# A change to a kernel

A Trainium2 kernel in raw Bass. Each change is traced through the code before it is run; then its result is given, and at the end why.

## The inputs

From the reference program:

~~~python
kernel_name = 'mk_decoder_preln_d1_seqx_r4_97a3f2'
~~~

The reference program's inputs, by name, type and shape:

~~~text
x: float32 [32, 112, 256]
ctx_1024: float32 [32, 375, 256]
L0_attn_wq: float32 [256, 8, 128]
L0_attn_wk: float32 [256, 8, 128]
L0_attn_wv: float32 [256, 8, 128]
L0_attn_wo: float32 [8, 128, 256]
L0_ffn_w1: float32 [1024, 256]
L0_ffn_b1: float32 [1024]
L0_ffn_w2: float32 [256, 1024]
L0_ffn_b2: float32 [256]
~~~

## The kernel

This version passes the check below. Parts that the changes do not touch are left out, as marked.

~~~python
from contextlib import ExitStack
from typing import Any, NamedTuple
import numpy as np
import concourse.bass as bass
from concourse import mybir
F32 = mybir.dt.float32
F16 = mybir.dt.float16
F32R = mybir.dt.float32r
BF16 = mybir.dt.bfloat16
I16 = mybir.dt.int16
ACT = mybir.ActivationFunctionType
ALU = mybir.AluOpType
AX_X = mybir.AxisListType.X
P = 128
BANK = 512
SLOTS = 4
UNROLL = 4
LN_EPS, RMS_EPS = 1e-5, 1e-6
QK_SCALE = 1.0 / 128.0
QK_LIFT = 32.0
GELU_C0 = float(np.sqrt(2.0 / np.pi))
GELU_C1 = GELU_C0 * 0.044715
ACT_FRAC, W_FRAC = 16.0, 64.0
Q_MIN, Q_MAX = -128.0, 127.0
ROTARY_BASE = 2500
class Batch(NamedTuple):
    base: Any
    off: int
    def plus(self, d):
        return Batch(self.base, self.off + d)
    def inside(self, total):
        return not isinstance(self.base, int) or 0 <= self.base + self.off < total
    def has(self, d):
        return not isinstance(self.base, int) or self.base + self.off - d >= 0
FIRST, SECOND, THIRD = Batch(0, -1), Batch(0, 0), Batch(0, 1)
def done(j):
    return j.base + j.off + 1
def half(j, n):
    return (j.base + j.off) * 2 + n + 1
def landed(j):
    return j.base * (16 // SLOTS) + 16 * (j.off // SLOTS) + 16
def decoder_layer(nc, x, ctx_rows, ctx_cols, wq, wk, wv, wo, w1_cols, b1, w2_cols, b2, tables, out):
    B, T, M = x.shape
    S = ctx_rows.shape[1]
    _, H, D = wq.shape
    HD = H * D
    F = b1.shape[0]
    MC = M // P
    FC = F // P
    SC = 3
    SP = S // SC
    HH = H // 2
    HALF = D // 2
    VW = D + 1
    OH = BANK // VW
    assert S == SC * SP and D == P and HH * T <= BANK and SP <= P and B % UNROLL == 0 and UNROLL % SLOTS == 0
    with ExitStack() as stack:
        def sb(name, shape, dt=F32):
            return stack.enter_context(nc.sbuf_tensor(name, shape, dt))
        def sem(name):
            return stack.enter_context(nc.semaphore(name))
        ident = sb("ident", [P, P])
# ... lines 63 to 99 left out
        xn1 = sb("xn1", [T, M])
        xnT_hi = sb("xnT_hi", [P, MC, T], F32R)
        xnT_lo = sb("xnT_lo", [P, MC, T], F32R)
        sq = sb("sq", [T, 2, HD])
        turn_c = sb("turn_c", [T, 2, HD])
        turn_s = sb("turn_s", [T, 2, HD])
# ... lines 106 to 114 stand in the diff
        oT_lo = sb("oT_lo", [P, H, T], F32R)
        x2 = sb("x2", [T, 2, M])
        xn2 = sb("xn2", [T, M])
        xn2T = sb("xn2T", [P, MC, T])
        ctxT = sb("ctxT", [P, 2, MC, S])
        h_sq = sb("h_sq", [SP, SC * T])
# ... lines 121 to 125 left out
        x3b = sb("x3b", [T, M])
        xq_int = sb("xq_int", [T, M], I16)
        xq = sb("xq", [T, M], BF16)
        xqT = sb("xqT", [P, MC, T], BF16)
        f_int = sb("f_int", [P, FC * T], I16)
        f_q = sb("f_q", [P, FC, T], BF16)
        y_all = sb("y_out", [P, SLOTS, M])
        y_out = y_all[0:T]
        w1_int = sb("w1_int", [P, FC * M], I16)
        w2_int = y_all[:, :, :].rearrange("p a m -> p (a m)").bitcast(I16)
# ... lines 136 to 142 stand in the diff
        oT_ps = psum[:, 2:4, 0:HH * T]
        y_ps = bank(6, M)[0:T]
        xn2T_ps = bank(6, MC * T)
        h_ps = bank(7, SC * T)[0:SP]
# ... lines 147 to 153 stand in the diff
        qkv_in = [sem(f"w{n}{c}_in") for n in "qkv" for c in range(MC)]
        x_landed = [sem(f"x_landed{s}") for s in range(SLOTS)]
        ctx_landed = [sem(f"ctx_landed{s}") for s in range(SLOTS)]
        ctxT_landed = [sem(f"ctxT_landed{s}") for s in range(SLOTS)]
        out_stored = [sem(f"out_stored{s}") for s in range(SLOTS)]
        ident_b_done, const_done, w_hi_done, w_lo_done, wo_done = map(sem, (
# ... lines 160 to 172 stand in the diff
        mv_done = [sem(f"mv_done{n}") for n in range(3)]
        ve_done = [sem(f"ve_done{n}") for n in range(3)]
# ... lines 175 to 182 stand in the diff
            "g_hi_done", "g_lo_done", "ctx_hi_done", "ctx_lo_done"))
        x3b_done, xq_int_done, xq_done, f_q_done, out_done = map(sem, (
# ... lines 185 to 191 stand in the diff
            for i in (FIRST, SECOND, THIRD):
                body(i)
            for n in range(2, UNROLL):
                body(Batch(0, n))
            with eng.Fori(1, end // UNROLL) as turn:
                base = eng.snap(turn * UNROLL)
                for u in range(UNROLL):
                    body(Batch(base, u))
            for n in range(end, B + 3):
                body(Batch(0, n))
        block = stack.enter_context(nc.Block())
        @block.sync
        def _(sp):
            def load_x(j):
                sp.dma_start(x_in[:, j.off % SLOTS, :], x_at(j)).then_inc(x_landed[j.off % SLOTS], 16)
            def load_ctx(j):
                sp.dma_start(ctx_in[:, j.off % 2], ctx_at(j)).then_inc(ctx_landed[j.off % SLOTS], 16)
            def load_ctxT(j):
                sp.dma_start(ctxT[:, j.off % 2], ctx_cols[bass.ds(j.base + j.off, 1)].rearrange(
                    "o (c p) s -> (o p) c s", p=P)).then_inc(ctxT_landed[j.off % SLOTS], 16)
# ... lines 212 to 216 left out
            sp.dma_start(ident[:, :], tables[0:P, 0:P]).then_inc(ident_in, 16)
# ... lines 218 to 222 left out
            sp.dma_start(cos_t[:, :], tables[P:P + T, 0:D]).then_inc(table_in, 16)
            sp.dma_start(sin_t[:, :], tables[P + T:P + 2 * T, 0:D]).then_inc(table_in, 16)
            sp.dma_start(b1_raw[:, :], b1.rearrange("(p c) -> p c", c=FC)).then_inc(b_in, 16)
            sp.dma_start(b2_raw[:, :], b2.rearrange("(o f) -> o f", o=1).broadcast_to([T, M])).then_inc(b_in, 16)
            load_ctx(Batch(0, 0))
            load_ctxT(Batch(0, 0))
            sp.wait_ge(w_lo_done, 3 * MC)
            sp.dma_start(w1_raw, w1_cols).then_inc(w1_in, 16)
            sp.dma_start(w2_raw, w2_cols).then_inc(w2_in, 16)
            sp.dma_start(wo_raw, wo.rearrange("h d m -> d h m")).then_inc(wo_in, 16)
            for n in range(1, SLOTS):
                if n > 1:
                    load_x(Batch(0, n))
# ... lines 236 to 243 stand in the diff
                                 y_out[:, d.off % SLOTS, :]).then_inc(out_stored[d.off % SLOTS], 16)
                nxt = c.plus(2)
                if c.inside(B) and nxt.inside(B):
                    sp.wait_ge(ctx_lo_done, done(c))
                    load_ctx(nxt)
# ... lines 249 to 258 stand in the diff
        def _(pool):
            pool.memset(nhalf[:, :], -0.5).then_inc(const_done, 1)
            pool.memset(ln_eps[:, :], LN_EPS).then_inc(const_done, 1)
            pool.memset(rms_eps[:, :], RMS_EPS / QK_LIFT ** 2).then_inc(const_done, 1)
            pool.memset(v_sb[:, :, D:VW], 1.0).then_inc(const_done, 1)
            pool.memset(pool_cell[:, :], 0.0).then_inc(const_done, 1)
            pool.wait_ge(const_done, 5)
            def carry_wait():
                pool.tensor_tensor(pool_cell[:, :], pool_cell[:, :], pool_cell[:, :], ALU.mult)
# ... lines 268 to 273 left out
            def rms_root(w, j):
                pool.wait_ge(qk_summed[w], done(j))
                pool.tensor_tensor(ms[:, w, :], ss[:, w, :], rms_eps[:, :], ALU.add).then_inc(qk_ms_done[w], 1)
                pool.wait_ge(qk_ms_done[w], done(j))
                pool.tensor_tensor(rms[:, w, :], ms[:, w, :], nhalf[:, 0:H], ALU.pow).then_inc(qk_rms_done[w], 1)
            def split_ctx(j):
                pool.wait_ge(ctx_hi_done, done(j))
                pool.tensor_tensor(ctx_lo[:, :, :], ctx_in[:, j.off % 2], ctx_hi[:, :, :].bitcast(F32),
                                   ALU.subtract).then_inc(ctx_lo_done, 1)
# ... lines 283 to 285 left out
            def mask_later_keys(j):
                pool.wait_ge(exp_done, done(j))
                carry_wait()
                p = p_sb.rearrange("k (h t) -> k h t", h=H)
                pool.affine_select(out=p, in_=p, compare_op=ALU.is_ge, fill=0.0, base=0,
                                   pattern=[[0, H], [1, T]], channel_multiplier=-1).then_inc(p_done, 1)
            def body(i):
                a, b, c, d, n, m = i, i.plus(-1), i.plus(-2), i.plus(-3), i.plus(1), i.plus(2)
                A, B_, C, D_, N, M_ = (j.inside(B) for j in (a, b, c, d, n, m))
                if i is FIRST:
                    root(0, n)
                if B_ and not A:
# ... lines 298 to 307 stand in the diff
                    rms_root(1, a)
                if C:
                    add_b2(c)
                if B_:
                    root(1, b)
                if M_:
                    root(0, m)
            iterations(pool, body)
        @block.vector
        def _(dve):
# ... lines 318 to 369 left out
            def normalise_x2(j):
                dve.wait_ge(rstd_done[1], done(j))
                dve.tensor_scalar(xn2[:, :], x2[:, j.off % 2, :], mv[1][:, 0:1], rstd[1][:, 0:1],
                                  ALU.subtract, ALU.mult).then_inc(xn2_done, 1)
            def sum_squares(w, j, hs=slice(0, H)):
                dve.wait_ge(qk_squared[w], done(j))
                return dve.tensor_reduce(ss[:, w, hs], heads(sq[:, w, :])[:, hs, :], AX_X, ALU.add)
            def heads(ap):
                return ap.rearrange("t (h d) -> t h d", h=H)
            def turn_cos(w, j):
                dve.wait_ge(qk_squared[w], done(j))
                dve.tensor_tensor(turn_c[:, w, :].rearrange("t (b h d) -> t b h d", b=2, d=D),
                                  (q_ps, k_ps)[w].rearrange("t b (h d) -> t b h d", d=D),
                                  cos_t[:, :].unsqueeze(1).unsqueeze(1).broadcast_to([T, 2, HH, D]),
                                  ALU.mult).then_inc(cos_done[w], 1)
            def turn_sin(w, j):
                halves = (q_ps, k_ps)[w].rearrange("t b (h two f) -> t (b h) two f", two=2, f=HALF)[:, :, ::-1, :]
                table = sin_t[:, :].rearrange("t (two f) -> t two f", two=2).unsqueeze(1).broadcast_to([T, H, 2, HALF])
                dve.tensor_tensor(turn_s[:, w, :].rearrange("t (h two f) -> t h two f", two=2, f=HALF),
                                  halves, table, ALU.mult).then_inc(sin_done[w], 1)
            def turn(w, j):
# ... lines 391 to 401 stand in the diff
                                         op0=ALU.add, op1=ALU.mult).then_inc(h_u_done, 1)
            def gelu_outer(j):
                dve.wait_ge(tanh_done, done(j))
                dve.scalar_tensor_tensor(out=g[:, :], in0=h_t[:, :], scalar=1.0,
                                         in1=h_ps, op0=ALU.add, op1=ALU.mult).then_inc(g_done, 1)
            def invert_sums(j):
                dve.wait_ge(o_ready, done(j))
                full = H // OH
                rest = H - full * OH
                for ps, hs, nb in ((o_ps[:, 0:full, :], slice(0, full * OH), full),
                                   (o_ps[:, full:full + 1, 0:rest * VW], slice(full * OH, H), 1)):
                    dve.reciprocal(rden[:, hs].rearrange("t (b h) -> t b h", b=nb).unsqueeze(3),
                                   ps.rearrange("t b (h e) -> t b h e", e=VW)[:, :, :, D:VW]).then_inc(rden_done, 1)
            def split_g(j):
                dve.wait_ge(g_hi_done, done(j))
                dve.tensor_tensor(g_lo[:, :, :].rearrange("s c t -> s (c t)"), g[:, :],
                                  g_hi[:, :, :].rearrange("s c t -> s (c t)").bitcast(F32),
                                  ALU.subtract).then_inc(g_lo_done, 1)
            def residual_ctx(j):
                dve.wait_ge(ctxout_ready, done(j))
                dve.scalar_tensor_tensor(out=x3[:, :], in0=ctx_ps, scalar=0.5, in1=x2[:, j.off % 2, :],
                                         op0=ALU.mult, op1=ALU.add).then_inc(x3_done, 1)
                dve.wait_ge(x3_done, done(j))
                layer_stats((2, x3[:, :], j))
            def quantise_x3(j):
                dve.wait_ge(rstd_done[2], done(j))
                dve.tensor_scalar(xq_int[:, :], x3[:, :], mv[2][:, 0:1], rstd[2][:, 0:1],
# ... lines 429 to 439 stand in the diff
                dve.tensor_tensor(oT_lo[:, hs, :].rearrange("p h t -> p (h t)"), oT_ps[:, n, :],
                                  oT_hi[:, hs, :].rearrange("p h t -> p (h t)").bitcast(F32),
                                  ALU.subtract).then_inc(oT_lo_done, 1)
            def clip_hidden(j):
                for n in range(2):
                    dve.wait_ge(f_int_done, half(j, n))
# ... lines 446 to 448 left out
            def residual_attention(j):
                dve.wait_ge(y_ready, done(j))
                dve.tensor_tensor(x2[:, j.off % 2, :], y_ps, x_in[:, j.off % SLOTS, :], ALU.add).then_inc(x2_done, 1)
            def residual_out(j):
                dve.wait_ge(f2_ready, done(j))
                dve.wait_ge(x3b_done, done(j))
                if j.has(SLOTS):
                    dve.wait_ge(out_stored[j.off % SLOTS], landed(j.plus(-SLOTS)))
                dve.scalar_tensor_tensor(out=y_out[:, j.off % SLOTS, :], in0=f2_ps, scalar=1.0 / (ACT_FRAC * W_FRAC),
                                         in1=x3b[:, :], op0=ALU.mult, op1=ALU.add).then_inc(out_done, 1)
            def body(i):
                a, b, c, d, n, m = i, i.plus(-1), i.plus(-2), i.plus(-3), i.plus(1), i.plus(2)
                A, B_, C, D_, N, M_ = (j.inside(B) for j in (a, b, c, d, n, m))
                if i is FIRST:
# ... lines 463 to 469 left out
                    dve.tensor_copy(ident_b[:, :], ident[:, :]).then_inc(ident_b_done, 1)
# ... lines 471 to 473 left out
                if i is SECOND:
                    normalise_x(n)
                    dve.wait_ge(table_in, 32)
                    turn_cos(0, a)
                    turn_sin(0, a)
                    sum_squares(0, a).then_inc(q_summed, 1)
                    split_xnT(n)
                    turn(0, a)
                    sum_squares(1, a).then_inc(k_summed, 1)
# ... lines 483 to 500 stand in the diff
                    layer_stats(x_rows(n))
                    clip_weights(1)
                    fixed_biases()
                if D_:
                    residual_out(d)
# ... lines 506 to 548 stand in the diff
                    wait_x(m)
                if B_:
                    dve.wait_ge(x2_done, done(b))
                if B_ or M_:
                    layer_stats(*([x2_rows(b)] if B_ else []), *([x_rows(m)] if M_ else []))
                if C:
                    clip_hidden(c)
            iterations(dve, body)
        @block.scalar
        def _(act):
            def copy(dst, src):
                return act.activation(dst, src, ACT.Copy)
            def split_projections():
                split_xnT(Batch(0, 0))
                for n in range(3):
                    for c in range(MC):
                        act.wait_ge(qkv_in[n * MC + c], 16)
                        copy(wqkv_hi[:, c, n, :], w_raw[:, c, n, :]).then_inc(w_hi_done, 1)
            def round_weights(n):
                act.wait_ge((w1_in, w2_in)[n], 16)
                act.activation((w1_int[:, :], w2_int)[n], (w1_raw, w2_raw)[n], ACT.Copy,
                               scale=W_FRAC).then_inc(w_int_done, 1)
# ... lines 571 to 580 stand in the diff
                               ACT.Square, scale=1.0 / (D ** 0.5 * QK_LIFT)).then_inc(qk_squared[w], 1)
            def copy_xn2T(j):
                act.wait_ge(xn2T_ready, done(j))
                copy(xn2T[:, :, :].rearrange("p c t -> p (c t)"), xn2T_ps).then_inc(xn2T_copied, 1)
            def softmax_exp(j):
                act.wait_ge(s_ready, done(j))
                act.activation(p_sb[:, :].rearrange("k (b n) -> k b n", b=2), s_ps, ACT.Exp,
                               scale=QK_SCALE / QK_LIFT ** 2).then_inc(exp_done, 1)
            def square_h(j):
                act.wait_ge(h_ready, done(j))
                act.activation(h_sq[:, :], h_ps, ACT.Square, scale=GELU_C1 ** 0.5).then_inc(h_squared, 1)
# ... lines 592 to 594 left out
            def split_g(j):
                act.wait_ge(g_done, done(j))
                copy(g_hi[:, :, :].rearrange("s c t -> s (c t)"), g[:, :]).then_inc(g_hi_done, 1)
            def split_ctx(j):
                act.wait_ge(ctx_landed[j.off % SLOTS], landed(j))
                if j.has(1):
                    act.wait_ge(ctxout_ready, done(j.plus(-1)))
                copy(ctx_hi[:, :, :], ctx_in[:, j.off % 2]).then_inc(ctx_hi_done, 1)
            def copy_v(n, j):
                act.wait_ge(v_ready, half(j, n))
                copy(v_sb[:, n * HH:(n + 1) * HH, 0:D],
                     v_ps[:, n, :].rearrange("t (h d) -> t h d", d=D)).then_inc(v_copied, 1)
            def split_oT(n, j):
                act.wait_ge(oT_ready, half(j, n))
                copy(oT_hi[:, n * HH:(n + 1) * HH, :].rearrange("p h t -> p (h t)"),
                     oT_ps[:, n, :]).then_inc(oT_hi_done, 1)
            def normalise_o(n, j):
                act.wait_ge(rden_done, 2 * done(j))
                for h in range(n * HH, (n + 1) * HH):
# ... lines 614 to 628 stand in the diff
            def hidden(j):
                for c in range(FC):
                    if c % (FC // 2) == 0:
                        act.wait_ge(f_ready, half(j, c // (FC // 2)))
                    last = act.activation(f_int[:, c * T:(c + 1) * T],
                                          f_ps[:, c // (FC // 2), (c % (FC // 2)) * T:(c % (FC // 2) + 1) * T],
                                          ACT.Relu, bias=b1_col[:, c:c + 1], scale=1.0 / W_FRAC)
                    if c % (FC // 2) == FC // 2 - 1:
                        last.then_inc(f_int_done, 1)
            def split_xnT(j):
                act.wait_ge(xnT_ready, done(j))
                copy(xnT_hi[:, :, :].rearrange("p c t -> p (c t)"), xnT_ps).then_inc(xnT_hi_done, 1)
            def body(i):
                a, b, c, d, n, m = i, i.plus(-1), i.plus(-2), i.plus(-3), i.plus(1), i.plus(2)
                A, B_, C, D_, N, M_ = (j.inside(B) for j in (a, b, c, d, n, m))
                if i is FIRST:
                    split_projections()
                    return
                if i is SECOND:
                    square_qk(0, a)
                    square_qk(1, a)
                    copy_v(0, a)
# ... lines 651 to 689 stand in the diff
                    split_xnT(n)
# ... lines 691 to 698 stand in the diff
                    hidden(c)
            iterations(act, body)
        @block.tensor
        def _(pe):
            def split_products(dst, pairs, first=True, last=True):
                terms = [(lh, rh) for l, r in pairs for lh, rh in ((l[0], r[0]), (l[0], r[1]), (l[1], r[0]))]
                for k, (lh, rh) in enumerate(terms):
                    product = pe.matmul(dst, lh, rh, start=first and k == 0, stop=last and k == len(terms) - 1)
                return product
            def project(w, j, ps, ready, only=None):
                for group in ([only] if only is not None else range(HD // BANK),):
                    for c in range(MC):
                        if i_first(j):
                            pe.wait_ge(w_lo_done, w * MC + c + 1)
                        for left, rights in ((xnT_hi, (wqkv_hi, wqkv_lo)), (xnT_lo, (wqkv_hi,))):
                            for n in group:
                                for right in rights:
                                    last = pe.matmul(ps[:, n, :], left[:, c, :], right[:, c, w, n * BANK:(n + 1) * BANK],
# ... lines 717 to 735 stand in the diff
                pe.wait_ge(v_copied, half(j, 1))
                for h in range(H):
                    at = (h % OH) * VW
                    last = pe.matmul(o_ps[:, h // OH, at:at + VW], p_sb[:, h * T:(h + 1) * T], v_sb[:, h, :],
                                     start=h % OH == 0, stop=h % OH == OH - 1 or h == H - 1, skip_group_check=True)
                last.then_inc(o_ready, 1)
            def transpose_o(n, j):
                pe.wait_ge(on_done, half(j, n))
                for h in range(n * HH, (n + 1) * HH):
                    last = pe.transpose(oT_ps[:, n, (h % HH) * T:(h % HH + 1) * T],
                                        on[:, h * D:(h + 1) * D], ident[0:T, 0:T])
                last.then_inc(oT_ready, 1)
            def project_out(heads, j):
                for h in heads:
                    if h % HH == 0:
                        if i_first(j):
                            pe.wait_ge(wo_done, 2 + h // HH)
                        pe.wait_ge(oT_lo_done, half(j, h // HH))
                    last = split_products(y_ps, [((oT_hi[:, h, :], oT_lo[:, h, :]), (wo_hi[:, h, :], wo_lo[:, h, :]))],
# ... lines 755 to 759 left out
            def transpose_rows(dst, src, ready):
                for c in range(MC):
                    last = pe.transpose(dst[:, c * T:(c + 1) * T], src[:, c * P:(c + 1) * P], ident[0:T, 0:T])
                last.then_inc(ready, 1)
            def ctx_hidden(j):
                pe.wait_ge(xn2T_copied, done(j))
                pe.wait_ge(ctxT_landed[j.off % SLOTS], landed(j))
                for c in range(SC):
                    for m in range(MC):
                        last = pe.matmul(h_ps[:, c * T:(c + 1) * T], ctxT[:, j.off % 2, m, c * SP:(c + 1) * SP], xn2T[:, m, :],
                                         start=m == 0, stop=m == MC - 1)
                last.then_inc(h_ready, 1)
            def ctx_out(j):
                pe.wait_ge(g_lo_done, done(j))
                pe.wait_ge(ctx_lo_done, done(j))
                last = split_products(ctx_ps, [((g_hi[:, c, :], g_lo[:, c, :]), (ctx_hi[:, c, :], ctx_lo[:, c, :]))
                                               for c in range(SC)])
                last.then_inc(ctxout_ready, 1)
            def transpose_xq(j):
                pe.wait_ge(xq_done, done(j))
                for m in range(MC):
                    last = pe.transpose(xqT_ps[:, m * T:(m + 1) * T], xq[:, m * P:(m + 1) * P], ident_b[0:T, 0:T])
                last.then_inc(xqT_ready, 1)
            def hidden_units(j):
# ... lines 784 to 786 left out
                for c in range(FC):
                    dst = f_ps[:, c // (FC // 2), (c % (FC // 2)) * T:(c % (FC // 2) + 1) * T]
                    for m in range(MC):
                        last = pe.matmul(dst, w1T[:, m, c, :], xqT[:, m, :], start=m == 0, stop=m == MC - 1)
                    if c % (FC // 2) == FC // 2 - 1:
                        last.then_inc(f_ready, 1)
            def out_units(j):
                for c in range(FC):
                    if c % (FC // 2) == 0:
                        pe.wait_ge(f_q_done, half(j, c // (FC // 2)))
                    last = pe.matmul(f2_ps, f_q[:, c, :], w2T[:, c, :], start=c == 0, stop=c == FC - 1)
                last.then_inc(f2_ready, 1)
            def body(i):
                a, b, c, d, n, m = i, i.plus(-1), i.plus(-2), i.plus(-3), i.plus(1), i.plus(2)
                A, B_, C, D_, N, M_ = (j.inside(B) for j in (a, b, c, d, n, m))
                if i is FIRST:
# ... lines 803 to 854 stand in the diff
                    pe.wait_ge(xn1_done, done(n))
                    if A:
                        pe.wait_ge(v_copied, half(a, 0))
                    transpose_rows(xnT_ps, xn1, xnT_ready)
                if B_:
                    project_out(range(0, HH // 2), b)
                if C:
                    transpose_xq(c)
                if B_:
# ... lines 864 to 869 left out
def tables_of(T, D):
    half = D // 2
# ... lines 872 to 879 left out
def columns_of(ctx_1024, w1, w2):
    B, S, M = ctx_1024.shape
# ... lines 882 to 900 left out
~~~

## The check

Each version is built for the chip and then run in the instruction-level simulator with its race detector on. The run must end, and the outputs must be finite and agree with the reference within bounds. A version can fail by a data race, a semaphore race, a deadlock, NaN or inf, wrong values, a read of memory that it has not written, or a refusal by the build. The simulator fills memory that was never written with NaN and refuses most reads of bytes that still belong to an earlier tile. The race detector takes semaphore waits and drains, with what follows from them, as order. Queue order serves between TensorE's matmuls and transposes, except in the row-tile case below; on another engine it does not order a compute instruction's write after an earlier compute instruction's read, whatever the distance. It also counts as data races, when nothing orders them, two engines on one PSUM bank and 32-partition quadrant, reads included; two matmuls from different row tiles of one tiling mode into one bank and quadrant; and two Pool instructions in which different Q7 cores both read or both write the same 16 partitions, the cores being counted from each operand's start partition. A wait on an engine's compute instruction covers its earlier compute instructions. Most reads of SBUF or PSUM bytes last written under another tensor's name are refused, padding included.

## Change 1, to the kernel above

~~~diff
--- before.py
+++ after.py
@@ -106,9 +106,8 @@
         ss = sb("ss", [T, 2, H])
         ms = sb("ms", [T, 2, H])
         rms = sb("rms", [T, 2, H])
-        qkn = sb("qkn", [T, 2, HD])
-        qkT_hi = sb("qkT_hi", [P, 2, H * T], F16)
-        qkT_lo = sb("qkT_lo", [P, 2, H * T], F16)
+        qk16 = sb("qk16", [T, 2, 2, HD], F16)
+        qkT = sb("qkT", [P, 2, 2 * H, T], F16)
         v_sb = sb("v_sb", [T, H, VW])
         rden = sb("rden", [T, H])
         oT_hi = sb("oT_hi", [P, H, T], F32R)
@@ -136,7 +135,6 @@
         psum = stack.enter_context(nc.psum_tensor("psum", [P, 8, BANK], F32))
         def bank(n, width, dt=F32):
             return psum[:, n, 0:width] if dt == F32 else psum[:, n, :].bitcast(dt)[:, 0:width]
-        qT_ps, kT_ps = psum[:, 0:2, 0:HH * T], psum[:, 2:4, 0:HH * T]
         q_ps, k_ps, v_ps = psum[0:T, 4:6, :], psum[0:T, 2:4, :], psum[0:T, 0:2, :]
         s_ps = psum[0:T, 0:2, 0:HH * T]
         o_ps = psum[0:T, 4:7, 0:OH * VW]
@@ -147,7 +145,7 @@
         ctx_ps = bank(7, M)[0:T]
         xqT_ps = bank(7, MC * T, BF16)
         f_ps = psum[:, 4:6, 0:FC // 2 * T]
-        f2_ps = bank(7, M)[0:T]
+        f2_ps = bank(3, M)[0:T]
         xnT_ps = bank(0, MC * T)
         ident_in, table_in, wo_in, w1_in, w2_in, b_in = map(sem, (
             "ident_in", "table_in", "wo_in", "w1_in", "w2_in", "b_in"))
@@ -160,13 +158,15 @@
             "ident_b_done", "const_done", "w_hi_done", "w_lo_done", "wo_done"))
         w_int_done, w_q_done, b_int_done, b_clip_done, b_done = map(sem, (
             "w_int_done", "w_q_done", "b_int_done", "b_clip_done", "b_done"))
-        xnT_ready, q_ready, k_ready, v_ready, qT_ready, kT_ready, s_ready, o_ready = map(sem, (
-            "xnT_ready", "q_ready", "k_ready", "v_ready", "qT_ready", "kT_ready", "s_ready", "o_ready"))
+        xnT_ready, q_ready, k_ready, v_ready, s_ready, o_ready = map(sem, (
+            "xnT_ready", "q_ready", "k_ready", "v_ready", "s_ready", "o_ready"))
         oT_ready, y_ready, xn2T_ready, h_ready, ctxout_ready, xqT_ready, f_ready, f2_ready = map(sem, (
             "oT_ready", "y_ready", "xn2T_ready", "h_ready", "ctxout_ready", "xqT_ready", "f_ready", "f2_ready"))
-        xnT_hi_done, q_squared, k_squared, v_copied, qT_hi_done, kT_hi_done = map(sem, (
-            "xnT_hi_done", "q_squared", "k_squared", "v_copied", "qT_hi_done", "kT_hi_done"))
-        qT_lo_done, kT_lo_done = sem("qT_lo_done"), sem("kT_lo_done")
+        xnT_hi_done, q_squared, k_squared, v_copied, q_hi_done, k_hi_done = map(sem, (
+            "xnT_hi_done", "q_squared", "k_squared", "v_copied", "q_hi_done", "k_hi_done"))
+        q_lo_done, k_lo_done = sem("q_lo_done"), sem("k_lo_done")
+        qT_landed = [sem(f"qT_landed{s}") for s in range(SLOTS)]
+        kT_landed = [sem(f"kT_landed{s}") for s in range(SLOTS)]
         exp_done, p_done, oT_hi_done, xn2T_copied, h_squared, tanh_done, xqT_copied, f_int_done = map(sem, (
             "exp_done", "p_done", "oT_hi_done", "xn2T_copied", "h_squared", "tanh_done", "xqT_copied", "f_int_done"))
         stat_done = [sem(f"stat_done{n}") for n in range(3)]
@@ -175,8 +175,8 @@
         rstd_done = [sem(f"rstd_done{n}") for n in range(3)]
         xn1_done, xnT_lo_done, q_summed, k_summed, q_cos_done, k_cos_done, q_sin_done, k_sin_done, q_turned, k_turned = map(sem, (
             "xn1_done", "xnT_lo_done", "q_summed", "k_summed", "q_cos_done", "k_cos_done", "q_sin_done", "k_sin_done", "q_turned", "k_turned"))
-        q_ms_done, k_ms_done, q_rms_done, k_rms_done, q_normed, k_normed, rden_done, on_done = map(sem, (
-            "q_ms_done", "k_ms_done", "q_rms_done", "k_rms_done", "q_normed", "k_normed", "rden_done", "on_done"))
+        q_ms_done, k_ms_done, q_rms_done, k_rms_done, rden_done, on_done = map(sem, (
+            "q_ms_done", "k_ms_done", "q_rms_done", "k_rms_done", "rden_done", "on_done"))
         oT_lo_done, x2_done, xn2_done, h_u_done, g_done, x3_done = map(sem, (
             "oT_lo_done", "x2_done", "xn2_done", "h_u_done", "g_done", "x3_done"))
         g_hi_done, g_lo_done, ctx_hi_done, ctx_lo_done = map(sem, (
@@ -185,7 +185,8 @@
             "x3b_done", "xq_int_done", "xq_done", "f_q_done", "out_done"))
         qk_summed, qk_turned = (q_summed, k_summed), (q_turned, k_turned)
         cos_done, sin_done = (q_cos_done, k_cos_done), (q_sin_done, k_sin_done)
-        qk_ms_done, qk_rms_done, qk_normed = (q_ms_done, k_ms_done), (q_rms_done, k_rms_done), (q_normed, k_normed)
+        qk_ms_done, qk_rms_done = (q_ms_done, k_ms_done), (q_rms_done, k_rms_done)
+        qk_hi_done, qk_lo_done, qkT_landed = (q_hi_done, k_hi_done), (q_lo_done, k_lo_done), (qT_landed, kT_landed)
         qk_squared = (q_squared, k_squared)
         def iterations(eng, body):
             end = B - UNROLL
@@ -236,8 +237,12 @@
                 else:
                     load_ctx(Batch(0, n))
                     load_ctxT(Batch(0, n))
+            def transpose_qk(w, j):
+                sp.wait_ge(qk_lo_done[w], done(j))
+                sp.dma_start_transpose(qkT[:, w], qk16[:, w].rearrange("t l n -> t (l n)")).then_inc(
+                    qkT_landed[w][j.off % SLOTS], 16)
             def body(i):
-                b, c, d = i.plus(-1), i.plus(-2), i.plus(-3)
+                a, b, c, d = i, i.plus(-1), i.plus(-2), i.plus(-3)
                 if d.inside(B):
                     sp.wait_ge(out_done, done(d))
                     sp.dma_start(out[bass.ds(d.base + d.off, 1)].rearrange("o t m -> (o t) m"),
@@ -249,10 +254,16 @@
                     sp.wait_ge(h_ready, done(c))
                     load_ctxT(nxt)
                 nxt = b.plus(SLOTS)
+                if a.inside(B):
+                    if b.inside(B):
+                        sp.wait_ge(s_ready, done(b))
+                    transpose_qk(0, a)
+                    transpose_qk(1, a)
                 if b.inside(B) and nxt.inside(B):
                     sp.wait_ge(x2_done, done(b))
                     load_x(nxt)
-            iterations(sp, body)
+            for n in range(-1, B + 3):
+                body(Batch(0, n))
             for s in range(SLOTS):
                 sp.wait_ge(out_stored[s], 16 * (B // SLOTS))
         @block.gpsimd
@@ -298,10 +309,10 @@
                     mask_later_keys(b)
                 if C:
                     split_ctx(c)
+                if A:
+                    rms_root(0, a)
                 if B_ and A:
                     mask_later_keys(b)
-                if A:
-                    rms_root(0, a)
                 if C:
                     root(2, c)
                 if A:
@@ -391,11 +402,13 @@
                 dve.wait_ge(cos_done[w], done(j))
                 dve.wait_ge(sin_done[w], done(j))
                 dve.tensor_tensor(turn_c[:, w, :], turn_c[:, w, :], turn_s[:, w, :], ALU.add).then_inc(qk_turned[w], 1)
-            def normalise_k(j):
-                dve.wait_ge(k_turned, done(j))
-                dve.wait_ge(k_rms_done, done(j))
-                dve.tensor_tensor(heads(qkn[:, 1, :]), heads(turn_c[:, 1, :]),
-                                  rms[:, 1, :].unsqueeze(2).broadcast_to([T, H, D]), ALU.mult).then_inc(k_normed, 1)
+            def split_qk(w, j):
+                dve.wait_ge(qk_hi_done[w], done(j))
+                for h in range(H):
+                    at = slice(h * D, (h + 1) * D)
+                    last = dve.scalar_tensor_tensor(out=qk16[:, w, 1, at], in0=turn_c[:, w, at], scalar=rms[:, w, h:h + 1],
+                                                    in1=qk16[:, w, 0, at], op0=ALU.mult, op1=ALU.subtract)
+                last.then_inc(qk_lo_done[w], 1)
             def gelu_inner(j):
                 dve.wait_ge(h_squared, done(j))
                 dve.scalar_tensor_tensor(out=h_t[:, :], in0=h_sq[:, :], scalar=GELU_C0, in1=h_ps,
@@ -429,11 +442,6 @@
                                   ALU.subtract, ALU.mult).then_inc(xq_int_done, 1)
                 dve.wait_ge(xq_int_done, done(j))
                 fixed(xq[:, :], xq_int[:, :]).then_inc(xq_done, 1)
-            def split_qkT(w, j):
-                dve.wait_ge((qT_hi_done, kT_hi_done)[w], done(j))
-                dve.tensor_tensor(qkT_lo[:, w, :].rearrange("p (b n) -> p b n", b=2), (qT_ps, kT_ps)[w],
-                                  qkT_hi[:, w, :].rearrange("p (b n) -> p b n", b=2),
-                                  ALU.subtract).then_inc((qT_lo_done, kT_lo_done)[w], 1)
             def split_oT(n, j):
                 dve.wait_ge(oT_hi_done, half(j, n))
                 hs = slice(n * HH, (n + 1) * HH)
@@ -483,18 +491,13 @@
                     turn_cos(1, a)
                     turn_sin(1, a)
                     turn(1, a)
-                    normalise_k(a)
+                    split_qk(0, a)
+                    split_qk(1, a)
                     clip_weights(0)
                     return
-                if B_:
-                    split_qkT(0, b)
                 if i is THIRD:
                     split_wo(0)
-                if C and A:
-                    normalise_x2(c)
-                if B_:
-                    split_qkT(1, b)
-                if C and not A:
+                if C:
                     normalise_x2(c)
                 if i is THIRD:
                     wait_x(n)
@@ -506,43 +509,43 @@
                 if A:
                     turn_cos(0, a)
                     turn_sin(0, a)
+                if C:
+                    gelu_inner(c)
+                if A:
                     sum_squares(0, a).then_inc(q_summed, 1)
                 if C:
-                    gelu_inner(c)
+                    gelu_outer(c)
+                if A:
+                    turn(0, a)
+                if C:
+                    split_g(c)
                 if N:
                     normalise_x(n)
-                if C:
-                    gelu_outer(c)
-                if A:
-                    turn(0, a)
-                if C:
-                    split_g(c)
                 if A:
                     turn_cos(1, a)
-                if B_:
-                    invert_sums(b)
-                if A:
                     turn_sin(1, a)
+                if C:
+                    residual_ctx(c)
                 if i is THIRD:
                     split_wo(1)
-                if C:
-                    residual_ctx(c)
-                if A:
-                    sum_squares(1, a, slice(0, HH))
+                if A:
+                    sum_squares(1, a).then_inc(k_summed, 1)
+                if B_:
+                    invert_sums(b)
+                if A:
+                    split_qk(0, a)
+                if C:
+                    quantise_x3(c)
                 if B_:
                     split_oT(0, b)
-                if C:
-                    quantise_x3(c)
-                if A:
-                    sum_squares(1, a, slice(HH, H)).then_inc(k_summed, 1)
+                if A:
+                    turn(1, a)
                 if B_:
                     split_oT(1, b)
-                if A:
-                    turn(1, a)
                 if N:
                     split_xnT(n)
                 if A:
-                    normalise_k(a)
+                    split_qk(1, a)
                 if B_:
                     residual_attention(b)
                 if M_:
@@ -571,10 +574,6 @@
             def split_wo():
                 act.wait_ge(wo_in, 16)
                 copy(wo_hi[:, :, :], wo_raw).then_inc(wo_done, 1)
-            def split_qkT(w, j):
-                act.wait_ge((qT_ready, kT_ready)[w], done(j))
-                copy(qkT_hi[:, w, :].rearrange("p (b n) -> p b n", b=2),
-                     (qT_ps, kT_ps)[w]).then_inc((qT_hi_done, kT_hi_done)[w], 1)
             def square_qk(w, j):
                 act.wait_ge((q_ready, k_ready)[w], done(j))
                 act.activation(sq[:, w, :].rearrange("t (b n) -> t b n", b=2), (q_ps, k_ps)[w],
@@ -614,15 +613,17 @@
                     last = act.activation(on[:, h * D:(h + 1) * D], o_ps[:, h // OH, (h % OH) * VW:(h % OH) * VW + D],
                                           ACT.Copy, scale=rden[:, h:h + 1])
                 last.then_inc(on_done, 1)
-            def normalise_q(n, j):
+            def normalise_qk(w, n, j):
                 if n == 0:
-                    act.wait_ge(q_turned, done(j))
-                    act.wait_ge(q_rms_done, done(j))
+                    act.wait_ge(qk_turned[w], done(j))
+                    act.wait_ge(qk_rms_done[w], done(j))
+                    if j.has(1):
+                        act.wait_ge(qkT_landed[w][(j.off - 1) % SLOTS], landed(j.plus(-1)))
                 for h in range(n * HH, (n + 1) * HH):
-                    last = act.activation(qkn[:, 0, h * D:(h + 1) * D], turn_c[:, 0, h * D:(h + 1) * D],
-                                          ACT.Copy, scale=rms[:, 0, h:h + 1])
+                    last = act.activation(qk16[:, w, 0, h * D:(h + 1) * D], turn_c[:, w, h * D:(h + 1) * D],
+                                          ACT.Copy, scale=rms[:, w, h:h + 1])
                 if n == 1:
-                    last.then_inc(q_normed, 1)
+                    last.then_inc(qk_hi_done[w], 1)
             def copy_xqT(j):
                 act.wait_ge(xqT_ready, done(j))
                 copy(xqT[:, :, :].rearrange("p c t -> p (c t)"), xqT_ps).then_inc(xqT_copied, 1)
@@ -651,39 +652,39 @@
                     copy_v(1, a)
                     split_xnT(n)
                     round_weights(0)
-                    normalise_q(0, a)
-                    normalise_q(1, a)
+                    normalise_qk(0, 0, a)
+                    normalise_qk(0, 1, a)
+                    normalise_qk(1, 0, a)
+                    normalise_qk(1, 1, a)
                     round_weights(1)
                     return
-                if B_:
-                    split_qkT(0, b)
                 if i is THIRD:
                     split_wo()
-                if B_:
-                    split_qkT(1, b)
+                if C:
+                    split_ctx(c)
                 if A:
                     square_qk(0, a)
-                if B_ and not A:
-                    softmax_exp(b)
                 if C:
                     copy_xn2T(c)
-                    split_ctx(c)
-                if B_ and A:
-                    softmax_exp(b)
-                if C:
                     square_h(c)
                     tanh_h(c)
-                if C:
                     split_g(c)
                 if A:
                     square_qk(1, a)
+                if B_:
+                    softmax_exp(b)
+                if A:
+                    normalise_qk(0, 0, a)
+                    normalise_qk(0, 1, a)
                 if B_:
                     normalise_o(0, b)
                     normalise_o(1, b)
+                if A:
+                    copy_v(0, a)
+                if B_:
                     split_oT(0, b)
                 if A:
-                    copy_v(0, a)
-                    normalise_q(0, a)
+                    copy_v(1, a)
                 if B_:
                     split_oT(1, b)
                 if N:
@@ -691,8 +692,8 @@
                 if C:
                     copy_xqT(c)
                 if A:
-                    copy_v(1, a)
-                    normalise_q(1, a)
+                    normalise_qk(1, 0, a)
+                    normalise_qk(1, 1, a)
                 if C:
                     if isinstance(c.base, int) and c.base + c.off == 0:
                         act.wait_ge(b_done, 2)
@@ -717,19 +718,12 @@
                                                      start=c == 0 and left is xnT_hi and right is wqkv_hi,
                                                      stop=c == MC - 1 and left is xnT_lo)
                     last.then_inc(ready, 1)
-            def transpose_qk(w, j):
-                pe.wait_ge(qk_normed[w], done(j))
+            def scores(j):
+                pe.wait_ge(qT_landed[j.off % SLOTS], landed(j))
+                pe.wait_ge(kT_landed[j.off % SLOTS], landed(j))
                 for h in range(H):
-                    last = pe.transpose((qT_ps, kT_ps)[w][:, h // HH, (h % HH) * T:(h % HH + 1) * T],
-                                        qkn[:, w, h * D:(h + 1) * D], ident[0:T, 0:T])
-                last.then_inc((qT_ready, kT_ready)[w], 1)
-            def scores(j):
-                pe.wait_ge(qT_lo_done, done(j))
-                pe.wait_ge(kT_lo_done, done(j))
-                for h in range(H):
-                    at = slice(h * T, (h + 1) * T)
                     last = split_products(s_ps[:, h // HH, (h % HH) * T:(h % HH + 1) * T],
-                                          [((qkT_hi[:, 1, at], qkT_lo[:, 1, at]), (qkT_hi[:, 0, at], qkT_lo[:, 0, at]))])
+                                          [((qkT[:, 1, h, :], qkT[:, 1, H + h, :]), (qkT[:, 0, h, :], qkT[:, 0, H + h, :]))])
                 last.then_inc(s_ready, 1)
             def weigh_values(j):
                 pe.wait_ge(p_done, done(j))
@@ -803,52 +797,43 @@
                     pe.wait_ge(ident_in, 16)
                 if A:
                     pe.wait_ge(xnT_lo_done, done(a))
-                if B_ and i is not THIRD:
-                    pe.wait_ge(v_copied, half(b, 1))
-                    transpose_qk(0, b)
-                    transpose_qk(1, b)
                 if i is THIRD:
                     pe.wait_ge(q_sin_done, done(b))
                 if A:
                     if a.has(3):
                         pe.wait_ge(f_int_done, half(a.plus(-3), 1))
                     project(0, a, q_ps, q_ready)
-                if i is THIRD:
-                    pe.wait_ge(v_copied, half(b, 1))
-                    transpose_qk(0, b)
-                    pe.wait_ge(k_sin_done, done(b))
-                    transpose_qk(1, b)
                 if D_:
                     out_units(d)
-                if B_ and not A:
-                    scores(b)
                 if C:
                     pe.wait_ge(xn2_done, done(c))
                     transpose_rows(xn2T_ps, xn2, xn2T_ready)
-                if B_ and A:
+                    ctx_hidden(c)
+                if D_:
+                    pe.wait_ge(out_done, done(d))
+                if i is THIRD:
+                    pe.wait_ge(k_sin_done, done(b))
+                if A:
+                    project(1, a, k_ps, k_ready)
+                if B_:
+                    pe.wait_ge(v_copied, half(b, 1))
                     scores(b)
                 if C:
-                    if c.has(1):
-                        pe.wait_ge(out_done, done(c.plus(-1)))
-                    ctx_hidden(c)
-                if A:
-                    project(1, a, k_ps, k_ready)
+                    ctx_out(c)
+                if A:
+                    if B_:
+                        pe.wait_ge(exp_done, done(b))
+                    project(2, a, v_ps, v_ready, only=0)
                 if B_:
                     if A:
                         pe.wait_ge(q_sin_done, done(a))
                     weigh_values(b)
-                if C:
-                    ctx_out(c)
-                if A:
-                    if B_:
-                        pe.wait_ge(exp_done, done(b))
-                    project(2, a, v_ps, v_ready, only=0)
+                if A:
+                    project(2, a, v_ps, v_ready, only=1)
                 if B_:
                     if A:
                         pe.wait_ge(k_sin_done, done(a))
                     transpose_o(0, b)
-                if A:
-                    project(2, a, v_ps, v_ready, only=1)
                 if B_:
                     transpose_o(1, b)
                 if N:
~~~

### Trace

1. Hunks in order.
   - Buffers: `qkn`, `qkT_hi` and `qkT_lo` go; `qk16 [T,2,2,HD]` F16 and `qkT [P,2,2H,T]` F16 come.
   - PSUM: `qT_ps`/`kT_ps` go; `f2_ps` moves from bank 7 to bank 3.
   - Semaphores: eight single ones go; `q_hi_done`, `k_hi_done`, `q_lo_done`, `k_lo_done` and 4+4 `qT_landed`/`kT_landed` come.
   - SP: adds `transpose_qk` and drops its Fori for `range(-1, B + 3)`.
   - Pool: `rms_root(0, a)` precedes the mask.
   - DVE: `split_qk` replaces `normalise_k` and `split_qkT`; the body is reordered.
   - ACT: `normalise_qk` replaces `normalise_q`; reordered.
   - PE: transposes of q and k go, `scores` reads `qkT`, reordered.

2. Sizes. `HD` fills two banks, so HD=1024, H=8, HH=4, OH=3. `qkn` was 8192 B per partition and `qk16` is 4·1024·2 = 8192 B. Both `qkT` versions take 8·H·T bytes. Semaphores grow by four. Space does not change.

3. Is the DMA transpose legal and correctly indexed? It is issued from SP (HWDGE), on 2-byte data, into SBUF. The Trainium skill's DMA page asks for exactly those, plus a partition count that is a multiple of 16. The source is `[T, 2048]` with column l·1024+h·128+d, so 128-column chunk l·8+h lands at `qkT[d, w, l*8+h, t]`. `scores` reads `h` and `H + h`, which matches. Both transposes are on SP, so there is one transposing stream.

4. Does SP's unrolling change its trips? The old list was -1, 0, 1, then 2..3, the loop from 4 to end, then end..B+2. The new range is the same. Batch 5: SP uses slot 1 and value 16·1+16 = 32. The others in the loop use base 4, off 1: 4·4+0+16 = 32. For base 4, off -1 (batch 3) the slot is 3 and the value 16-16+16 = 16, which is right.

5. Is `qk16` overwritten during its DMA? `normalise_qk(w, 0, j)` waits on `qkT_landed[w]` of j-1 before writing hi. `split_qk` waits `qk_hi_done`, so its lo write follows too. The DMA waits `qk_lo_done(j)`, incremented on the last of eight DVE instructions and covering the earlier ones. Hi precedes lo. Both halves have a writer before the first read.

6. Is `qkT` overwritten during scores? SP waits `s_ready(b)` before transposing a. `scores(b)` waits both landed semaphores, each at the full count, and no two DMAs are in flight on one semaphore.

7. Could `turn_c`, `rms` or `ss` be rewritten early? In the steady state `split_qk(0,a)` precedes `split_xnT(n)` on DVE, whose `xnT_lo_done` gates the next q project, then `q_squared`, then `turn_cos(0)`. For w=1 the next k project follows `xn2_done(c)`, whose DVE instruction comes after `split_qk(1)`. At THIRD there is no C. There `split_qk(0/1, 0)` precedes `clip_weights(0)`, `layer_stats` and `fixed_biases`, whose bodies are left out. Their own waits are not printed, and `normalise_k` formerly read `turn_c` in the same position. Nothing printed shows a race. Pool's next `rms` write waits `qk_summed(a+1)`, after DVE's `split_qk(a)`, which followed ACT's read.

8. Bank 3 for `f2_ps`. The last user is `oT_ps` of batch c, one iteration earlier. `project_out` waited `oT_lo_done` of both halves before `out_units(d)`. Afterwards PE waits `out_done(d)` before `project(1, a)`. That wait stands under `if D_`, so it holds in the tail before `transpose_o` too. The bank is clean.

9. Bank 7 lost its `out_done` wait. `ctx_hidden(c)` needs `xn2T_copied(c)`, an ACT instruction after `copy_xqT(d)`; `ctx_ps(d)` was read before `xq_done(d)`. `ctx_out` waits `g_lo_done`, after `gelu_outer`.

10. Banks 0 and 1. `scores(b)` waits `v_copied` half 1, and `xnT_lo_done(a)` has cleared the bank 0 transposes. Both v projects follow `exp_done(b)`. Does `copy_v(0,a)` overwrite `v_sb` while `weigh_values(b)` reads it, now that v half 0 is issued first? ACT runs `normalise_o(b)` before the copy, and that waits `rden_done`, which waits `o_ready(b)`. Ordered.

11. Banks 4 to 6. Project q waits `f_int_done` of d. `weigh_values` waits `q_sin_done(a)`, and bank 6's xn2T was copied before `ctx_hidden`. In the tail `out_units(d)` waits `f_q_done`, so `f_ps` has been read. Banks 2 and 3: `transpose_o` follows `k_sin_done(a)`.

12. Is there a cycle in the middle trip?
    - PE: q, `out_units(d)`, xn2T, h, `out_done(d)`, k, scores.
    - DVE: `normalise_x2`, `residual_out(d)`, `turn_cos(0)`, gelu, `turn(0)`, `turn_cos(1)`. `residual_out` needs only `f2_ready(d)`, already issued, and older events.
    - ACT: square q, h work, square k, exp, then `normalise_qk(0)`. This needs `q_turned` (DVE is past it) and `q_rms_done`, which Pool issues before the mask.
    - DVE `invert_sums(b)` needs the mask, which needs exp. It does not need `normalise_qk`.
    - `split_oT`, `turn(1)`, `split_xnT`, `split_qk(1)`: ACT reaches `normalise_qk(1)` after `copy_xqT(c)`. That needs `xq_done` and project_out's first half, both from earlier DVE work.
    - SP waits out, ctx_lo, h, s, then `qk_lo`; all come before the next scores.
    No cycle.

13. The ends. SECOND: ACT `normalise_qk(1)` needs `turn(1,a)`, which DVE issues before `split_qk(0)`. SP transposes batch 0 with no b. THIRD: PE waits `q_sin_done(0)` and `k_sin_done(0)` before reusing the banks. i=B: Pool's mask precedes `split_ctx(c)`, and exp(b) needs scores, which precede `ctx_out` on PE. There is no circle.

14. Values. hi = fp16(q·rms) and lo = q·rms − hi, as the old split did after transposing. The three products are unchanged. FP16 outputs go to SBUF, so PSUM's write-width rule is not touched.

15. Forecast: the riskiest new access is the SP transpose rewriting `qkT`, closed by `sp.wait_ge(s_ready, done(b))`. What remains is the builder's view of the 3-D transpose destination, and the left-out self-waits at THIRD. No printed line shows a failure, so a pass is expected.

Verdict before the run: it passes the check (chance of passing: 77 in 100).

### Result

The version passed the check. It also gave the right result on a Trainium2 chip.

## Why change 1 passed

A near version failed with a data race:

~~~text
RaceCondition: Single-core race (core 0)
READ(v_sb) without proper synchronization with prior op WRITE(v_sb) which is Activation instruction #43, but this READ is only synchronized with Activation instructions through #34.
Prior Instruction I-1822 : ACT Activation wait:S[v_ready]>=3 out=[dt.float32@v_sb_set:[[1032, 112], [129, 4], [1, 128]]] in=[dt.float32@psum_set:[[4096, 112], [1, 512]], 0, 1, 0] func=ActivationFunctionType.Copy  update:S[v_copied]++1
[cut]
~~~

From that version to this one:

~~~diff
--- before.py
+++ after.py
@@ -263,5 +263,6 @@
                     sp.wait_ge(x2_done, done(b))
                     load_x(nxt)
-            iterations(sp, body)
+            for n in range(-1, B + 3):
+                body(Batch(0, n))
             for s in range(SLOTS):
                 sp.wait_ge(out_stored[s], 16 * (B // SLOTS))
@@ -676,12 +677,14 @@
                     normalise_qk(0, 0, a)
                     normalise_qk(0, 1, a)
-                    copy_v(0, a)
                 if B_:
                     normalise_o(0, b)
                     normalise_o(1, b)
                 if A:
+                    copy_v(0, a)
+                if B_:
+                    split_oT(0, b)
+                if A:
                     copy_v(1, a)
                 if B_:
-                    split_oT(0, b)
                     split_oT(1, b)
                 if N:
~~~

The easiest place to break is `v_sb`, which has one copy for all batches. Change 1 makes PE issue `project(2, a, v_ps, v_ready, only=0)` before `weigh_values(b)`; before, `weigh_values(b)` came first. So the first `v_ready` for batch a no longer shows that the values of batch b have been read.

The order now comes from ACT. `copy_v(0, a)` stands after `normalise_o(0, b)`, which runs `act.wait_ge(rden_done, 2 * done(j))`. The reciprocals that raise `rden_done` follow `dve.wait_ge(o_ready, done(j))`, and `o_ready` is on the last matmul of `weigh_values`. That matmul covers the earlier PE reads.

In the near version `copy_v(0, a)` stood before `normalise_o(0, b)`. Its message names the write I-1822, with `wait:S[v_ready]>=3`. That is `half(j, 0)` for batch 1, four heads of 128 in 112 partitions. The unordered read of `v_sb` is a matmul of `weigh_values` for batch 0, which had waited only for `v_copied` of batch 0: `weigh_values` is the only printed reader, and for batch 1 it waits for `v_copied` 4, which covers this write. The message lists the write as the prior one, so nothing made the refill for batch 1 wait for the reads of batch 0. The SP loop in the same diff does not touch `v_sb`.

The new `qkT` is guarded in turn by `sp.wait_ge(s_ready, done(b))`.

The trace in hindsight. The forecast was right. Step 10 decided it: it asked whether `copy_v(0,a)` overwrites `v_sb` under `weigh_values(b)` and closed it through `rden_done` and `o_ready(b)`, the order the near version lacked. Step 15 named the `qkT` rewrite as riskiest instead; its guard is real too. No step's conclusion proved false here, but step 3's "exactly those" left out the page's 32-byte SBUF alignment. With 112 partitions the second half of `qkT` starts 16·112·2 = 3584 bytes in, which is 112·32, so the offset keeps it. Step 7 rested on left-out bodies at THIRD (`clip_weights`, `layer_stats`, `fixed_biases`), and step 3 left T unchecked. The near message prints 112 partitions, which is 7·16. The pass settles that the build takes the 3-D transpose destination and that the checker finds no race at THIRD. The chip run shows only a right result.

To carry over. When a projection is issued ahead of the matmuls that still read the previous batch's single-buffered copy, check that the engine refilling that copy waits on something that follows those matmuls, because the projection's own ready semaphore no longer does.
